# A change to a kernel

A Trainium2 kernel in Tile. Each change is traced through the code before it is run; then its result is given, and at the end why.

## The inputs

From the reference program:

~~~python
kernel_name = 'mk_pixart_resid_d2_seqx_r4_76b3ec'
~~~

The reference program's inputs, by name, type and shape:

~~~text
x: float32 [1, 2048, 256]
ctx_1024: float32 [1, 1601, 256]
condB_tau: float32 [1]
fside_BxS2_0: float32 [1, 1601]
condB_pt: float32 [1]
_lenS2: int32 [1]
L0_xcond_Wq: float32 [256, 256]
L0_xcond_bq: float32 [256]
L0_xcond_Wk: float32 [256, 256]
L0_xcond_bk: float32 [256]
L0_xcond_Wv: float32 [256, 256]
L0_xcond_bv: float32 [256]
L0_xcond_Wo: float32 [256, 256]
L0_xcond_bo: float32 [256]
L0_ffn_router_w: float32 [8, 256]
L0_ffn_router_b: float32 [8]
L0_ffn_expert_w: float32 [8, 256, 256]
L0_ffn_expert_b: float32 [8, 256]
L1_xcond_W_a: float32 [256, 256]
L1_xcond_W_c: float32 [256, 512]
L1_ffn_slot_init: float32 [64, 256]
L1_ffn_w1: float32 [512, 128]
L1_ffn_b1: float32 [128]
L1_ffn_w2: float32 [128, 64]
L1_ffn_b2: float32 [64]
L1_ffn_tau: float32 [1]
L1_ffn_Wih: float32 [768, 256]
L1_ffn_Whh: float32 [768, 256]
L1_ffn_bih: float32 [768]
L1_ffn_bhh: float32 [768]
L1_ffn_wq: float32 [256, 64]
L1_ffn_bq: float32 [64]
L1_ffn_wk: float32 [256, 64]
L1_ffn_bk: float32 [64]
L1_ffn_wv: float32 [256, 256]
L1_ffn_bv: float32 [256]
L1_ffn_ln_g: float32 [256]
L1_ffn_ln_b: float32 [256]
L1_ffn_wvp: float32 [256, 256]
L1_ffn_bvp: float32 [256]
L1_ffn_wo: float32 [256, 256]
L1_ffn_bo: float32 [256]
~~~

## The kernel

This version passes the check below. Parts that the changes do not touch are left out, as marked.

~~~python
from contextlib import ExitStack
import numpy as np
import concourse.bass as bass
import concourse.tile as tile
from concourse import mybir
from concourse.masks import make_identity
from concourse._compat import with_exitstack
F32 = mybir.dt.float32
F32R = mybir.dt.float32r
BF16 = mybir.dt.bfloat16
I32 = mybir.dt.int32
AF = mybir.ActivationFunctionType
ALU = mybir.AluOpType
AX = mybir.AxisListType
PSUM = bass.MemoryType.PSUM
P = 128
T = 2048
D = 256
S = 1601
NT = T // P
LB = 512
NLB = T // LB
TPB = LB // P
NS = (S + P - 1) // P
H = 16
E = D // H
HP = 32
NG = 4
NE = 8
NSLOT = 64
NW = 64
NK = NW + 1
EPS = 1e-5
HR, W = 64, 3
ROW_OFF, ROW_SHIFT = W * E, W * E + 2
NROW = 3 * E + 4
VW = E + 1
SP = 1608
CH = SP // 4
DP = 13
PADDED = -3e38
def srows(i):
    return min(P, S - i * P)
@with_exitstack
# ... lines 45 to 51 stand in the diff
        n = src.shape[0] // rows
        t = pool.tile([rows, n, cols], F32, name=name + "_sb", **kw)
        (engine or nc.sync).dma_start(t, src.rearrange("(c p) n -> p c n", p=rows))
        return t
    def load_rows(pool, name, rows=P, engine=None):
        t = pool.tile([rows, a[name].shape[0]], F32, name=name + "_b")
        (engine or nc.gpsimd).dma_start(t, a[name].partition_broadcast(rows))
        return t
    ident = keep.tile([P, P], F32, name="ident")
    make_identity(nc, ident)
    mhalf = keep.tile([P, 4], F32, name="mhalf")
    nc.gpsimd.memset(mhalf, -0.5)
    def layer_norm_stats(src, n, rows=P):
        stats = work.tile([P, 4, 6], F32, name="ln_stats")
        mv = work.tile([P, 4, 2], F32, name="ln_mv")
        for i in range(n):
            nc.vector.bn_stats(stats[:rows, i, :], src[:, i, :])
        for i in range(n):
            nc.vector.bn_aggr(mv[:rows, i, :], stats[:rows, i, :])
        ve = work.tile([P, 4], F32, name="ln_ve")
        nc.vector.tensor_scalar_add(ve[:rows, :n], mv[:rows, :n, 1], EPS)
        rstd = work.tile([P, 4], F32, name="ln_rstd")
        nc.gpsimd.tensor_tensor(rstd[:rows, :n], ve[:rows, :n], mhalf[:rows, :n], ALU.pow)
        return mv, rstd
    def layer_norm_apply(src, dst, i, stats, rows=P):
        mv, rstd = stats
        nc.vector.tensor_scalar(
            dst[:, i, :], src[:, i, :], mv[:rows, i, 0:1], rstd[:rows, i : i + 1],
            ALU.subtract, ALU.mult,
        )
    def layer_norm(src, dst, n, rows=P):
        stats = layer_norm_stats(src, n, rows)
        for i in range(n):
            layer_norm_apply(src, dst, i, stats, rows)
    def transpose_block(xn, dst, ps_pool, tag):
        for c in range(2):
            ps = ps_pool.tile([P, LB], F32, tag=tag, name="tr_ps")
            for t in range(TPB):
                nc.tensor.transpose(
                    ps[:, t * P : (t + 1) * P], xn[:, t, c * P : (c + 1) * P], ident
                )
            if c == 0:
                nc.vector.tensor_copy(dst[:, c, :], ps)
            else:
                nc.scalar.copy(dst[:, c, :], ps)
    xnT = keep.tile([P, 2, LB], F32, name="xnT")
    ew = keep.tile([P, 2, NE * D], F32, name="expert_wT_sb")
    rw = keep.tile([P, 2, NE], F32, name="router_wT_sb")
    rb = keep.tile([P, NE], F32, name="router_b_b")
    eb = keep.tile([NE, D], F32, name="eb")
    rev = keep.tile([P, 1, NE], F32, name="rev")
    gate_0 = keep.tile([P, TPB, NE], F32, name="gate_0")
    def load_experts():
        nc.sync.dma_start(ew, a["expert_wT"].rearrange("(c p) n -> p c n", p=P))
        nc.sync.dma_start(rw, a["router_wT"].rearrange("(c p) n -> p c n", p=P))
        nc.sync.dma_start(rb, a["router_b"].partition_broadcast(P))
        nc.sync.dma_start(eb, a["expert_b"])
        rev_i = work.tile([P, 1, NE], I32, name="rev_i", bufs=1)
        nc.gpsimd.iota(rev_i, pattern=[[0, 1], [-1, NE]], base=NE, channel_multiplier=0)
        nc.vector.tensor_copy(rev, rev_i)
    def route(xT, ps, pool, gate):
        full = [P, TPB, NE]
        for t in range(TPB):
            for c in range(2):
                nc.tensor.matmul(
                    ps[:, t, :], xT[:, c, t * P : (t + 1) * P], rw[:, c, :],
                    start=c == 0, stop=c == 1,
                )
        lg = pool.tile(full, F32, name="r_lg")
        nc.vector.tensor_tensor(lg, ps, rb.unsqueeze(1).to_broadcast(full), ALU.add)
        mx = pool.tile([P, TPB, 1], F32, name="r_mx")
        nc.vector.tensor_reduce(mx, lg, AX.X, ALU.max)
        d = pool.tile(full, F32, name="r_d")
        nc.vector.tensor_tensor(d, lg, mx.to_broadcast(full), ALU.subtract)
# ... lines 126 to 132 left out
        at = pool.tile([P, TPB, 1], F32, name="r_at")
        nc.vector.tensor_reduce(at, d, AX.X, ALU.max)
        nc.vector.tensor_tensor(gate, d, at.to_broadcast(full), ALU.is_equal)
        nc.vector.tensor_tensor(gate, gate, w.to_broadcast(full), ALU.mult)
        yield
    with (
        tc.tile_pool(name="att", bufs=1) as att,
        tc.tile_pool(name="dram", bufs=1, space=bass.MemoryType.DRAM) as dram,
        tc.tile_pool(name="ps_s", bufs=2, space=PSUM) as ps_s,
        tc.tile_pool(name="ps_a", bufs=1, space=PSUM) as ps_a,
        tc.manual_schedule(),
    ):
        kt_all = att.tile([P, NG, 2, SP], F32R, name="kt")
        kt = [kt_all[:, g] for g in range(NG)]
        v = att.tile([P, NS, H * VW + HP - VW + 1], F32, name="v")
        nq = 3
        qt = [att.tile([P, 2, LB], F32R, name=f"qt{n}") for n in range(nq)]
        ql = [att.tile([P, 2, LB], F32R, name=f"ql{n}") for n in range(nq)]
        hi_lo = [att.tile([P, LB], F32R, name=f"q{w}") for w in ("hi", "lo")]
        kb_all = att.tile([P, NG, 2, SP], BF16, name="kb")
        kb = [kb_all[:, g] for g in range(NG)]
        qb = [att.tile([P, 2, LB], BF16, name=f"qb{n}") for n in range(2)]
        one_two = [att.tile([P, LB], BF16, name=f"qp{w}") for w in range(2)]
# ... lines 156 to 159 left out
        q_rows = [
            [
                [dram.tile([P * W, LB], t, name=f"q_rows{b}{n}{t == BF16:d}") for n in range(2)]
# ... lines 163 to 166 left out
        def store_rows(rows, at, t, span=slice(None)):
            dst = rows.rearrange("(p w) s -> p w s", w=W)[:, at, span]
            src = raw(t)[:, span].unsqueeze(1)
            nc.sync.dma_start(dst, src.to_broadcast([P, dst.shape[1], dst.shape[2]]))
        def head_rows(rows, g, h):
            n = 2 * E * W
            at = h * HR * W + (g % 2) * n
            return rows[at : at + n, :].rearrange("(l r) s -> r l s", l=2)
        def fetch_rows(dst, rows, g):
            for h in range(2):
                nc.sync.dma_start(
                    raw(dst[h * HR : h * HR + W * E]), head_rows(rows, g, h)
                )
        def two():
            return ps_s.tile([P, 2, LB], F32, tag="psc", name="s_ps")
        def small():
            return ps_a.tile([P, LB], F32, tag="pa1", name="a1_ps")
        def big():
            return ps_a.tile([P, 2, LB], F32, tag="pa2", name="a2_ps")
        def turn(ps, src, t, c, n=P):
            nc.tensor.transpose(ps[:, t * P : (t + 1) * P], src[:, t, c * P : c * P + n], ident)
        def largest(u, banks=(2, 1)):
# ... lines 189 to 191 left out
            def scores(n, i):
                if n == 0:
                    kept["mx"] = att.tile([P, 2, TPB, 4, 2], F32, name="mx", bufs=2)
                m = min(banks[i % 2], 64 - n)
                flat = kept["mx"].rearrange("p a t c h -> p (a t c h)")
                if banks[i % 2] == 1:
                    ps = small().unsqueeze(1)
                else:
                    ps = two() if i % 2 else big()
                for k in range(m):
                    h, c = (n + k) % 2, (n + k) // 2 % 4
                    t, pl = (n + k) // 8 % 4, (n + k) // 32
                    rows = slice(h * HR, h * HR + ROW_SHIFT)
                    nc.tensor.matmul(
                        ps[:, k, :CH], qb[u % 2][rows, pl, t * P : (t + 1) * P],
                        kb[g][rows, pl, c * CH : (c + 1) * CH], start=True, stop=True,
                    )
                nc.vector.tensor_reduce(flat[:, n : n + m], ps[:, :m, :CH], AX.X, ALU.max)
# ... lines 210 to 214 left out
            def least():
                mx = kept["mx"]
                neg = att.tile([P, 2, TPB, 2], F32, name="neg", bufs=2)
                nsp = kept["nsp"] = att.tile([P, TPB, 2, 2, 2], F32, name="nsp", bufs=2)
# ... lines 219 to 226 left out
            def turned():
                ps = small()
                nsp = kept["nsp"]
                nT = att.tile([8, LB], F32, name="nT")
                for t in range(TPB):
                    nc.tensor.transpose(
                        ps[:8, t * P : (t + 1) * P],
                        nsp[:, t].rearrange("p a h w -> p (a h w)"), ident,
                    )
                nc.scalar.copy(nT, ps[:8, :])
                for pl in range(2):
                    for h in range(2):
                        r = h * HR + ROW_SHIFT
                        nc.sync.dma_start(
                            raw(q[r : r + 2, pl, :]),
                            nT[(pl * 2 + h) * 2 : (pl * 2 + h) * 2 + 2, :],
                        )
            yield None, least
            yield None, turned
        def first_part(hi, ps, bias):
# ... lines 247 to 253 stand in the diff
            cols = att.tile([P, 7], F32, name="cols")
            d = proj.tile([P, DP], F32, name="d")
            def load_ctx(engine, half, c):
                s0, sn = half * 2 * CH, (2 * CH, S - 2 * CH)[half]
                engine.dma_start(ctxT[:, c, s0 : s0 + sn], ctxT_in[:, c, s0 : s0 + sn])
            def load_x(engine, lb):
                ts = slice(lb * TPB, (lb + 1) * TPB)
                engine.dma_start(x_sb[:, ts, :], x_in[:, ts, :])
            nc.scalar.dma_start(cols, a["cols"])
            wk = load(proj, "WkT_h", D)
            load_ctx(nc.scalar, 0, 1)
            load_ctx(nc.sync, 0, 0)
# ... lines 266 to 270 left out
            wv = load(proj, "WvT", D)
            bk, bq, bv = cols[:, 0:2], cols[:, 2:4], cols[:, 4:6]
            nc.gpsimd.memset(ctxT[:, :, S:], 0.0)
# ... lines 274 to 277 left out
            tau4 = proj.tile([P, 1], F32, name="tau4")
            nc.vector.tensor_scalar_mul(tau4, cols[:, 6:7], 0.25)
            nc.vector.tensor_scalar_mul(bk, bk, tau4)
            nc.vector.tensor_scalar_mul(wk, wk, tau4)
            pick = x_sb[:, 3 * TPB : 3 * TPB + 2, :].rearrange("p t d -> p (t d)")
            pick = pick.bitcast(BF16).rearrange("p (k l r) -> p k l r", k=4, l=2)
            nc.vector.memset(pick, 0.0)
            picked = pick.rearrange("p k l (h r) -> p k l h r", h=2)
            from_ident = ident.rearrange("p (h r) -> p h r", h=2)
            for k, ws in enumerate(((0, 1), (2,), (0, 2), (1,))):
                for w in ws:
                    for pl in range(2):
                        nc.vector.tensor_copy(
                            picked[:, k, pl, :, w : W * E : W],
                            from_ident[:, :, pl * E : (pl + 1) * E],
                        )
            pick_off = proj.tile([2, P], BF16, name="pick_off")
            nc.vector.memset(pick_off, 0.0)
            at_off = slice(ROW_OFF, ROW_OFF + 2)
            nc.vector.tensor_copy(
# ... lines 298 to 303 stand in the diff
            off_b = proj.tile([P, 2, DP], BF16, name="off_b")
            off_rows = [dram.tile([4, P * DP], F32, name="off_rows0"),
                        dram.tile([2, P * DP], BF16, name="off_rows1")]
            idle = ew.rearrange("p c n -> p (c n)")
            off_r = idle[:2, 2 * SP : 2 * SP + SP // 2].bitcast(BF16)
            def offsets():
                nc.vector.tensor_scalar_mul(d, d, 0.25)
                nc.vector.memset(raw(off_t), 1.0)
                for off in (off_b, off_t):
                    nc.vector.tensor_copy(off[:, 0, :], d)
                    nc.vector.tensor_tensor(off[:, 1, :], d, raw(off)[:, 0, :], ALU.subtract)
                for rows, off in zip(off_rows[::-1], (off_b, off_t)):
                    nc.sync.dma_start(rows.rearrange("w (p j) -> p w j", p=P), raw(off))
                nc.sync.dma_start(off_r, off_rows[1][:, :SP])
# ... lines 318 to 325 left out
            khi = proj.tile([P, SP], F32R, name="khi")
            klo = proj.tile([P, SP], F32R, name="klo")
            k1 = proj.tile([P, SP], BF16, name="k1")
            k2 = proj.tile([P, SP], BF16, name="k2")
            khi_of = khi, idle[:, 0:SP].bitcast(F32R)
            klo_of = klo, idle[:, SP : 2 * SP].bitcast(F32R)
            def keys(n, half, part, ps):
                s0 = (half * 2 + part) * CH
                for c in range(2):
                    nc.tensor.matmul(
                        ps[:, part, :CH], wk[:, c, n * P : (n + 1) * P],
                        ctxT[:, c, s0 : s0 + CH], start=c == 0, stop=c == 1,
                    )
            def pieces(t, half):
                return t[:, half * 2 * CH : (half + 1) * 2 * CH].rearrange(
                    "p (k s) -> p k s", k=2
                )
            def first_keys(n, half, ps, hi):
                first_part(pieces(hi, half), ps[:, :, :CH], bk[:, n : n + 1])
            def second_keys(n, half, ps, hi, lo):
                second_part(
                    pieces(lo, half), pieces(hi, half), ps[:, :, :CH], bk[:, n : n + 1]
                )
            def store_search_keys(n, span=slice(None)):
                store_rows(k_rows[n], slice(0, 2), k1, span)
                store_rows(k_rows[n], slice(2, 3), k2, span)
            def fetch_search_keys(g):
                fetch_rows(kb[g], k_rows[g // 2], g)
            def spread(g):
                hi, lo = khi_of[g // 2], klo_of[g // 2]
                for w, t in ((1, hi), (2, hi), (0, lo)):
                    for h in range(2):
                        for pl in range(2):
                            f = h * HR + (2 * (g % 2) + pl) * E
                            nc.sync.dma_start(
# ... lines 361 to 381 stand in the diff
                def stats():
                    rstd_of.append(layer_norm_stats(xb, TPB))
                yield stats
                for half in range(2):
                    def norm(half=half):
                        for t in range(half * 2, half * 2 + 2):
                            layer_norm_apply(xb, xn, t, rstd_of[0])
                    yield norm
                for c in range(2):
                    def turned(c=c):
                        ps = small()
                        for t in range(TPB):
                            turn(ps, xn, t, c)
                        nc.scalar.copy(xnT[:, c, :], ps)
                    yield turned
                for n in range(2):
                    def project(n=n):
                        ps = small()
                        for c in range(2):
                            nc.tensor.matmul(
                                ps, wq[:, c, n * P : (n + 1) * P], xnT[:, c, :],
# ... lines 403 to 410 stand in the diff
                        for t in (one_two, hi_lo):
                            second_part(t[1], t[0], ps, b)
                        store_queries(lb, n)
                    yield project
            def store_queries(lb, n):
                search, rows = q_rows[1][lb % 2][n], q_rows[0][lb % 2][n]
                store_rows(search, slice(0, W, 2), one_two[0])
# ... lines 418 to 423 stand in the diff
                    s0 = (half * 2 + part) * CH
                    for k, t in enumerate((k1, k2)):
                        nc.tensor.matmul(
                            ps[:, part, :CH], pick[:, k, pl, :], t[:, s0 : s0 + CH],
                            start=k == 0, stop=False,
                        )
                    nc.tensor.matmul(
                        ps[:, part, :CH], pick_off, off_r[:, s0 : s0 + CH],
                        start=False, stop=True,
                    )
                dst = pieces(kb[0][:, pl, :], half)
                if scalar:
                    nc.scalar.copy(dst, ps[:, :, :CH])
                else:
                    nc.vector.tensor_copy(dst, ps[:, :, :CH])
            kept_q = []
            def pick_queries(ps, b):
                first_part(one_two[0], ps, b)
                second_part(one_two[1], one_two[0], ps, b)
                kept_q.append((ps, b))
                pick_keys(1, 0, True)
                to = big()
                for pl in range(2):
                    for k in range(2):
                        nc.tensor.matmul(
                            to[:, pl, :], pick[:, 2 + k, pl, :], one_two[k],
                            start=k == 0, stop=k == 1,
                        )
                nc.scalar.activation(qb[0][:, 0, :], to[:, 0, :], AF.Identity, bias=ones)
                nc.vector.tensor_scalar_add(qb[0][:, 1, :], to[:, 1, :], ones)
            def residual(lb):
                for t in range(lb * TPB, (lb + 1) * TPB):
                    nc.gpsimd.tensor_tensor(x_sb[:, t, :], x_sb[:, t, :], bo, ALU.add)
# ... lines 457 to 459 left out
            def fill(u):
# ... lines 461 to 463 left out
                for h in range(2):
                    src = head_rows(rows, g, h).rearrange("(e w) l s -> e w l s", w=W)
                    nc.sync.dma_start(
                        raw(ql[u % nq][h * HR : h * HR + W * E : W]), src[:, W - 1]
# ... lines 468 to 472 left out
            ps_of = [two() for _ in range(2)]
            for part in range(2):
                keys(0, 0, part, ps_of[0])
            first_keys(0, 0, ps_of[0], k1)
            second_keys(0, 0, ps_of[0], k1, k2)
            for part in range(2):
                keys(0, 1, part, ps_of[1])
            first[1]()
            first[2]()
            first_keys(0, 1, ps_of[1], k1)
            second_keys(0, 1, ps_of[1], k1, k2)
            store_search_keys(0)
            first[3]()
            first[4]()
            pick_keys(0, 0, False)
            first_keys(0, 0, ps_of[0], khi)
            second_keys(0, 0, ps_of[0], khi, klo)
            first[5]()
# ... lines 491 to 500 stand in the diff
                fetch_offsets(off_rows[0], kt_all, 0, 1)
                fetch_offsets(off_rows[1], kb_all, 1, NG)
                fill_search(1)
                fetch_search_keys(1)
                fill(1)
                spread(1)
                fetch_offsets(off_rows[0], kt_all, 1, NG)
# ... lines 508 to 532 stand in the diff
                for g in (2, 3):
# ... lines 534 to 544 stand in the diff
            fill_search(2)
            load_x(nc.sync, 1)
        with (
            tc.tile_pool(name="att2", bufs=2) as att2,
            tc.tile_pool(name="esp", bufs=5) as esp,
            tc.tile_pool(name="ps_o", bufs=1, space=PSUM) as ps_o,
        ):
            nat_of = {}
            wo = load(att2, "WoT", D, bufs=1)
            bo = att2.tile([P, D], F32, name="bo", bufs=1)
            nc.sync.dma_start(bo, a["bo"].partition_broadcast(P))
            def bias():
                bvr = att2.tile([P, 2, P], F32, tag="osb", name="bvr")
                for c in range(2):
                    nc.vector.tensor_copy(bvr[:, c, :], bv[:, c : c + 1].to_broadcast([P, P]))
                ps = small()
# ... lines 561 to 568 left out
            LEAD, PER, NSL = 6, 22, 2 * NS
# ... lines 570 to 573 left out
            def finish(u, acc):
                lb, g = divmod(u, NG)
                osb = att2.tile([P, TPB, P], F32, name="osb")
                nc.scalar.copy(osb.rearrange("p t q -> p (t q)"), acc)
                if g == 0:
                    nat_of[lb] = att2.tile([P, TPB, D], F32, name="nat", bufs=1)
                nat = nat_of[lb]
                def rows():
                    ps = small()
# ... lines 583 to 586 left out
                    nc.vector.reciprocal(rec, ps[:, :, :, E : E + 1])
                    nc.vector.tensor_tensor(
                        nat[:, :, g * NG * E : (g + 1) * NG * E].rearrange(
                            "p t (j r) -> p t j r", r=E
                        ),
                        ps[:, :, :, 0:E], rec.to_broadcast([P, TPB, NG, E]), ALU.mult,
# ... lines 593 to 596 left out
                aT = att2.tile([P, 2, LB], F32, name="aT", bufs=1)
                for c in range(2):
                    def turned(c=c):
                        ps = small()
                        for t in range(TPB):
                            turn(ps, nat, t, c)
                        nc.scalar.copy(aT[:, c, :], ps)
                    yield turned
                for half in range(2):
                    def out_half(half=half):
                        ps = small().rearrange("p (t d) -> p t d", t=2)
                        for tt in range(2):
                            t = half * 2 + tt
# ... lines 610 to 614 left out
                        xs = x_sb[:, lb * TPB + half * 2 : lb * TPB + half * 2 + 2, :]
                        nc.vector.tensor_tensor(xs, xs, ps, ALU.add)
                    yield out_half
            def block_0():
                steps = list(block(0))[:5]
                routed = []
                def begin():
                    ps = small()[:, : TPB * NE].rearrange("p (t e) -> p t e", e=NE)
                    routed.append(route(xnT, ps, att2, gate_0))
                    next(routed[0])
                return steps + [begin, lambda: next(routed[0])]
            def weigh(u, i, acc, es):
                n = srows(i)
                for j in range(NG):
                    h = (u % NG) * NG + j
                    nc.tensor.matmul(
                        acc[HP * j : HP * (j + 1), :], v[:n, i, h * VW : h * VW + HP],
                        es[j // 2][:n, j % 2, :], start=i == 0, stop=i == NS - 1,
                    )
                if i == NS - 1:
# ... lines 635 to 637 left out
            for u in range(NU):
                acc = None
                for i in range(NS):
                    if (u, i) == (0, 1):
                        later.append(bias)
# ... lines 643 to 648 left out
                    if u % NG == 0 and i == 2 and u // NG + 1 < NLB:
                        later.extend(block(u // NG + 1))
                        later.append(lambda lb=u // NG + 1: residual(lb))
                    n = srows(i)
                    es = []
                    for pl in range(2):
                        slot = (u * NS + i) * 2 + pl
                        one = two_banks = None
                        ready = later and slot >= free
                        if done < due(slot) and ahead and not (ready and done + 1 > due(slot)):
# ... lines 659 to 665 left out
                        if pl == 0 and two_banks:
                            two_banks()
                        ps = two()
                        for k, q in enumerate((qt, ql)):
                            for h in range(2):
                                rows = slice(h * HR, h * HR + NROW)
                                nc.tensor.matmul(
                                    ps[:n, h, :], kt[u % NG][rows, pl, i * P : i * P + n],
                                    q[u % nq][rows, pl, :], start=k == 0, stop=k == 1,
                                )
                        e = esp.tile([P, 2, LB], F32, name="es")
                        nc.scalar.activation(e[:n], ps[:n], AF.Exp)
                        es.append(e)
                        if pl == 1:
# ... lines 680 to 686 left out
                            shift.pop(0)()
                        elif ready and (not two_banks or slot > free or len(later) > 6):
                            later.pop(0)()
                            free = slot + (2 if len(later) > 3 else 3)
                    if i == 0:
                        acc = ps_o.tile([P, LB], F32, tag="po", name="acc")
                    before = (u, i, acc, es)
                if u + nq < NU:
                    assert u % NG != 1 or len(later) < 2, (u, len(later))
                    fill(u + nq)
                    fill_search(u + nq)
            weigh(*before)
            while later:
                later.pop(0)()
    late = ctx.enter_context(tc.tile_pool(name="late", bufs=1))
    moe = ctx.enter_context(tc.tile_pool(name="moe", bufs=2))
    slot = ctx.enter_context(tc.tile_pool(name="slot", bufs=1))
    y_pool = ctx.enter_context(tc.tile_pool(name="ps_y", bufs=3, space=PSUM))
    ps_pool = ctx.enter_context(tc.tile_pool(name="ps", bufs=4, space=PSUM))
    si_pool = ctx.enter_context(tc.tile_pool(name="ps_si", bufs=1, space=PSUM))
    ctx.enter_context(tc.manual_schedule())
    def bank(shape, name):
        return ps_pool.tile(shape, F32, tag="ps", name=name)
    ctx_sb = late.tile([P, NS, D], F32, name="ctx_sb")
    nfull = S // P
    nc.sync.dma_start(
        ctx_sb[:, :nfull, :], a["ctx"][: nfull * P, :].rearrange("(i p) d -> p i d", p=P)
    )
    nc.sync.dma_start(ctx_sb[: S - nfull * P, nfull, :], a["ctx"][nfull * P :, :])
    wa = load(late, "W_aT", D)
    wc = load(late, "W_cT", D)
    sT = load(late, "slotT", NSLOT)
# ... lines 719 to 723 left out
    wsk = load(late, "wk", D // 4)
    wsv = load(late, "wv", D)
    wvp = load(late, "wvp", D)
    wout = load(late, "wo", D)
    slen_i = late.tile([P, 1], I32, name="slen_i")
# ... lines 729 to 735 left out
    nc.gpsimd.dma_start(s_nat, a["slot"])
# ... lines 737 to 748 left out
    def normed(lb, xn, xT):
        xb = x_sb[:, lb * TPB : (lb + 1) * TPB, :]
        stats = layer_norm_stats(xb, TPB)
        yield
        for t in range(TPB):
            layer_norm_apply(xb, xn, t, stats)
        yield
        for c in range(2):
            ps = bank([P, LB], "tr_ps")
            for t in range(TPB):
                nc.tensor.transpose(
                    ps[:, t * P : (t + 1) * P], xn[:, t, c * P : (c + 1) * P], ident
                )
            nc.scalar.copy(xT[:, c, :], ps)
            yield
    turned_of, gate_of = {0: xnT}, {0: gate_0}
    def turned_gate(lb):
        gate = gate_of[lb]
        ps = bank([NE, LB], "g_ps")
        for t in range(TPB):
            nc.tensor.transpose(ps[:, t * P : (t + 1) * P], gate[:, t, :], ident)
        gT = moe.tile([NE, LB], F32, name="gT")
        nc.scalar.copy(gT, ps)
        return gT
    def front(lb):
        xn = moe.tile([P, TPB, D], F32, name="xn2")
        xT = moe.tile([P, 2, LB], F32, name="xT2")
        yield from normed(lb, xn, xT)
        turned_of[lb] = xT
        ps = bank([P, TPB, NE], "r_ps")
        gate_of[lb] = moe.tile([P, TPB, NE], F32, name="r_gate")
        yield from route(xT, ps, moe, gate_of[lb])
    def experts(lb):
        xT, gate = turned_of[lb], gate_of[lb]
        xb = x_sb[:, lb * TPB : (lb + 1) * TPB, :]
        gT = None
        for t in range(TPB):
            tok = slice(t * P, (t + 1) * P)
            for pair in range(NE // 2):
# ... lines 788 to 803 left out
            if t % 2:
                ps = y_pool.tile([P, 2, D], F32, tag="y", name="eb_ps")
                for k in range(2):
                    tok = slice((t - 1 + k) * P, (t + k) * P)
# ... lines 808 to 811 left out
    def window():
# ... lines 813 to 816 left out
        hi = late.tile([P, 1], F32, name="hi")
        nc.vector.tensor_scalar(hi, pt, 16.0, slen, ALU.add, ALU.min)
# ... lines 819 to 821 left out
        base_i = late.tile([P, 1], I32, name="base_i")
        nc.vector.tensor_copy(base_i, base)
        nc.vector.tensor_copy(base, base_i)
        at_i = late.tile([NW, 1], I32, name="at_i")
        nc.gpsimd.iota(at_i, pattern=[[0, 1]], base=0, channel_multiplier=1)
        at = late.tile([NW, 1], F32, name="at")
        nc.vector.tensor_copy(at, at_i)
        nc.vector.tensor_tensor(at, at, base[:NW, :], ALU.add)
        nc.vector.tensor_copy(at_i, at)
        ew_w = late.tile([NW, D], F32, name="ew_w")
        nc.gpsimd.indirect_dma_start(
            ew_w, None, a["ctx"], bass.IndirectOffsetOnAxis(ap=at_i, axis=0)
        )
        yield
        def in_window(pos, n, name):
            t = late.tile([P, n], F32, name=name)
            nc.vector.tensor_scalar(t, pos, lo, None, ALU.is_ge)
            nc.vector.scalar_tensor_tensor(t, pos, hi, t, ALU.is_le, ALU.mult)
# ... lines 840 to 846 left out
        posr_i = late.tile([P, NW], I32, name="posr_i")
# ... lines 848 to 860 left out
        row_i = late.tile([P, NS], I32, name="row_i")
        nc.gpsimd.iota(row_i, pattern=[[P, NS]], base=0, channel_multiplier=1)
        row = late.tile([P, NS], F32, name="row")
        nc.vector.tensor_copy(row, row_i)
        ins = in_window(row, NS, "ins")
        gs = gauss(row, NS, "gs")
# ... lines 867 to 873 left out
        ps = bank([P, 2, NW], "eT_ps")
        for c in range(2):
            nc.tensor.transpose(ps[:, c, :], ew_w[:, c * P : (c + 1) * P], ident[:NW, :NW])
# ... lines 877 to 880 left out
        ps = bank([1, D], "out_ps")
        for i in range(NS):
            n = srows(i)
            nc.tensor.matmul(
                ps, gs[:n, i : i + 1], ctx_sb[:n, i, :], start=i == 0, stop=i == NS - 1
# ... lines 886 to 889 left out
        ps = bank([P, 2], "oT_ps")
# ... lines 891 to 897 left out
        ps = bank([P, 2, NW], "m_ps")
# ... lines 899 to 908 left out
        ps = bank([NK, D], "ew_ps")
# ... lines 910 to 915 left out
    def windowed(lb):
        xb = x_sb[:, lb * TPB : (lb + 1) * TPB, :]
        full = [P, TPB, NK]
        xn = moe.tile([P, TPB, D], F32, name="xn3")
        xT = moe.tile([P, 2, LB], F32, name="xT3")
        yield from normed(lb, xn, xT)
        m, neg, nout, evw = ready["window"]
        ps = bank(full, "s3_ps")
# ... lines 924 to 942 left out
        ps = bank([NK, LB], "t3_ps")
        for t in range(TPB):
            nc.tensor.transpose(ps[:, t * P : (t + 1) * P], sc[:, t, :], ident)
        scT = moe.tile([NK, LB], F32, name="scT")
        nc.scalar.copy(scT, ps)
        yield
        for half in range(2):
            ps = bank([P, 2, D], "o3_ps")
            for tt in range(2):
                tok = slice((half * 2 + tt) * P, (half * 2 + tt + 1) * P)
# ... lines 953 to 960 left out
            xs = xb[:, half * 2 : half * 2 + 2, :]
            nc.gpsimd.tensor_tensor(xs, xs, th, ALU.add)
            yield
    xn4 = slot.tile([P, NT, D + 1], F32, name="xn4")
    nc.gpsimd.memset(xn4[:, :, D : D + 1], 1.0)
    aT = slot.tile([NSLOT + 1, T], F32, name="aT4")
    psi = si_pool.tile([NSLOT, D + 1], F32, name="si_ps")
    hidden = {}
    def slots():
        smT = slot.tile([P, 2, 1], F32, name="smT")
# ... lines 971 to 976 left out
        ps = bank([P, 1], "b1_ps")
# ... lines 978 to 981 left out
        brz = slot.tile([NSLOT, 2 * D], F32, name="brz")
        nc.vector.tensor_tensor(brz, bih[:, 0 : 2 * D], bhh[:, 0 : 2 * D], ALU.add)
        ps = bank([NSLOT, 2 * D], "rz_ps")
# ... lines 985 to 990 left out
        hn = slot.tile([NSLOT, D], F32, name="hn")
        ps = bank([NSLOT, D], "hn_ps")
# ... lines 993 to 999 left out
    def weights(lb):
        tl = slice(lb * TPB, (lb + 1) * TPB)
        full = [P, TPB, NSLOT]
        xb = xn4[:, tl, 0:D]
        xT = moe.tile([P, 2, LB], F32, name="xT4")
        yield from normed(lb, xb, xT)
        ps = bank([P, LB], "h_ps")
        for c in range(2):
            nc.tensor.matmul(ps, w1[:, c, :], xT[:, c, :], start=c == 0, stop=c == 1)
        hT = moe.tile([P, LB], F32, name="hT")
        nc.scalar.activation(hT, ps, AF.Gelu, bias=b1)
        yield
        ps = bank(full, "l_ps")
# ... lines 1013 to 1021 left out
        rest = moe.tile(full, F32, name="rest")
        for t in range(TPB):
            nc.vector.max(mx8[:, t, :], lg[:, t, :])
            nc.vector.match_replace(rest[:, t, :], mx8[:, t, :], lg[:, t, :], -3e38)
        yield
        nc.vector.tensor_tensor(rest, rest, lg, ALU.not_equal)
# ... lines 1028 to 1032 left out
        nc.vector.tensor_tensor(lg, lg, rest, ALU.mult)
# ... lines 1034 to 1043 left out
        ps = bank([NSLOT + 1, LB], "at_ps")
        for t in range(TPB):
            nc.tensor.transpose(ps[:, t * P : (t + 1) * P], alpha[:, t, :], ident)
        nc.scalar.copy(aT[:, lb * LB : (lb + 1) * LB], ps)
# ... lines 1048 to 1059 left out
    for lb in range(NLB):
        beside = [front(lb + 1) if lb + 1 < NLB else None]
        if lb == 0:
            beside += [after(window(), slots())]
        else:
            beside += [windowed(lb - 1), weights(lb - 2) if lb > 1 else None]
        beside = in_turn(*beside)
        for n, _ in enumerate(experts(lb)):
            for _ in range(1 if n % 2 == 0 else 2):
                next(beside, None)
        for _ in beside:
            pass
    for _ in in_turn(windowed(NLB - 1), weights(NLB - 2)):
        pass
    for _ in weights(NLB - 1):
        pass
    den = slot.tile([NSLOT, 1], F32, name="den")
    nc.vector.tensor_scalar_add(den, psi[:, D : D + 1], 1e-8)
    nc.vector.reciprocal(den, den)
    si = slot.tile([NSLOT, D], F32, name="si")
    nc.vector.tensor_scalar_mul(si, psi[:, 0:D], den)
    def turned(src, name):
        ps = bank([P, 2, NSLOT], name + "_ps")
        for c in range(2):
            nc.tensor.transpose(
                ps[:, c, :], src[:, c * P : (c + 1) * P], ident[:NSLOT, :NSLOT]
            )
        t = slot.tile([P, 2, NSLOT], F32, name=name)
        nc.vector.tensor_copy(t, ps)
        return t
    siT = turned(si, "siT")
    brz, hn = hidden["gates"]
    psz = bank([NSLOT, 2 * D], "rz_ps")
    psn = bank([NSLOT, D], "in_ps")
    for ps, span in ((psz, slice(0, 2 * D)), (psn, slice(2 * D, 3 * D))):
        for c in range(2):
            nc.tensor.matmul(
                ps, siT[:, c, :], wih[:, c, span], start=c == 0, stop=c == 1
            )
    rz = slot.tile([NSLOT, 2 * D], F32, name="rz")
    nc.vector.tensor_tensor(rz, brz, psz, ALU.add)
    nc.scalar.activation(rz, rz, AF.Sigmoid)
    bn = slot.tile([NSLOT, D], F32, name="bn")
    nc.vector.tensor_tensor(bn, psn, bih[:, 2 * D : 3 * D], ALU.add)
    nc.vector.tensor_tensor(hn, hn, rz[:, 0:D], ALU.mult)
    nc.vector.tensor_tensor(hn, hn, bn, ALU.add)
    nc.scalar.activation(hn, hn, AF.Tanh)
    sn = slot.tile([NSLOT, D], F32, name="sn")
    nc.vector.tensor_tensor(sn, s_nat, hn, ALU.subtract)
    nc.vector.tensor_tensor(sn, sn, rz[:, D : 2 * D], ALU.mult)
    nc.vector.tensor_tensor(sn, sn, hn, ALU.add)
    snT = turned(sn, "snT")
    qk = []
    for wt, b, name in ((wsq, bsq, "q4"), (wsk, bsk, "k4")):
        ps = bank([NSLOT, NSLOT], name + "_ps")
        for c in range(2):
            nc.tensor.matmul(ps, wt[:, c, :], snT[:, c, :], start=c == 0, stop=c == 1)
        t = slot.tile([NSLOT, NSLOT], F32, name=name)
        nc.vector.tensor_scalar_add(t, ps, b)
        qk.append(t)
# ... lines 1120 to 1122 left out
    v4 = slot.tile([NSLOT, D], F32, name="v4")
    nc.vector.tensor_tensor(v4, psv, bsv, ALU.add)
    ps = bank([NSLOT, NSLOT], "qk_ps")
    nc.tensor.matmul(ps, qk[0], qk[1], start=True, stop=True)
    nmx = slot.tile([NSLOT, 1], F32, name="nmx4")
    nc.vector.tensor_reduce(nmx, ps, AX.X, ALU.max, negate=True)
    scale = float((D // 4) ** -0.5)
    nc.vector.tensor_scalar_mul(nmx, nmx, scale)
    pa = slot.tile([NSLOT, NSLOT], F32, name="pa4")
    ssum = slot.tile([NSLOT, 1], F32, name="ssum")
    nc.scalar.activation(pa, ps, AF.Exp, bias=nmx, scale=scale, accum_out=ssum)
    nc.vector.reciprocal(ssum, ssum)
    nc.vector.tensor_scalar_mul(pa, pa, ssum)
    ps = bank([NSLOT, NSLOT], "pt_ps")
    nc.tensor.transpose(ps, pa, ident[:NSLOT, :NSLOT])
    paT = slot.tile([NSLOT, NSLOT], F32, name="paT")
    nc.vector.tensor_copy(paT, ps)
    ps = bank([NSLOT, D], "sc_ps")
    nc.tensor.matmul(ps, paT, v4, start=True, stop=True)
    y = slot.tile([NSLOT, 1, D], F32, name="y4")
# ... lines 1143 to 1148 left out
    ps = bank([NSLOT, D], "sv_ps")
    for c in range(2):
        nc.tensor.matmul(ps, yT[:, c, :], wvp[:, c, :], start=c == 0, stop=c == 1)
    sv = slot.tile([NSLOT, D], F32, name="sv")
    nc.vector.tensor_tensor(sv, ps, bvp, ALU.add)
    svT = turned(sv, "svT")
    ps = bank([NSLOT, D], "s2_ps")
# ... lines 1156 to 1159 left out
    for t2 in range(NT // 2):
        ps = bank([P, 2, D], "f_ps")
# ... lines 1162 to 1166 left out
        o = moe.tile([P, 2, D], F32, name="o", bufs=3)
        tl = slice(t2 * 2, t2 * 2 + 2)
        nc.vector.tensor_tensor(o, x_sb[:, tl, :], ps, ALU.add)
        nc.sync.dma_start(o_out[:, tl, :], o)
def lay_out(i):
    c = np.ascontiguousarray
    def heads(wT):
        n = wT.shape[0]
        return wT.reshape(n, 2, 4, 2, E).transpose(0, 1, 3, 2, 4).reshape(n, D)
# ... lines 1176 to 1183 left out
    got = {
        "x": i["x"][0],
        "ctx": i["ctx_1024"][0],
        "ctxT": i["ctx_1024"][0].T,
# ... lines 1188 to 1198 left out
        "expert_wT": i["L0_ffn_expert_w"].transpose(2, 0, 1).reshape(D, NE * D),
# ... lines 1200 to 1202 left out
        "slot": i[f + "slot_init"],
# ... lines 1204 to 1215 left out
        "wk": i[f + "wk"],
        "bsk": i[f + "bk"][:, None],
        "wv": i[f + "wv"],
# ... lines 1219 to 1242 left out
~~~

## The check

Each version is built for the chip and then run in the instruction-level simulator with its race detector on. The run must end, and the outputs must be finite and agree with the reference within bounds. A version can fail by a data race, a semaphore race, a deadlock, NaN or inf, wrong values, a read of memory that it has not written, or a refusal by the build. The simulator fills memory that was never written with NaN and refuses most reads of bytes that still belong to an earlier tile. Tile gives a tile its slot at its first write; tiles of one tag take their slots in the order in which the code first writes them, while other ready work may be reordered; a deadlock over slots is found when the kernel is built. The race detector takes semaphore waits and drains, with what follows from them, as order. Queue order serves between TensorE's matmuls and transposes, except in the row-tile case below; on another engine it does not order a compute instruction's write after an earlier compute instruction's read, whatever the distance. It also counts as data races, when nothing orders them, two engines on one PSUM bank and 32-partition quadrant, reads included; two matmuls from different row tiles of one tiling mode into one bank and quadrant; and two Pool instructions in which different Q7 cores both read or both write the same 16 partitions, the cores being counted from each operand's start partition. A wait on an engine's compute instruction covers its earlier compute instructions. Most reads of SBUF or PSUM bytes last written under another tensor's name are refused, padding included.

## Change 1, to the kernel above

~~~diff
--- before.py
+++ after.py
@@ -45,7 +45,7 @@
 def body(ctx: ExitStack, tc: tile.TileContext, a: dict, out: bass.AP):
     nc = tc.nc
     keep = ctx.enter_context(tc.tile_pool(name="keep", bufs=1))
-    work = ctx.enter_context(tc.tile_pool(name="work", bufs=4))
+    work = ctx.enter_context(tc.tile_pool(name="work", bufs=2))
     x_sb = keep.tile([P, NT, D], F32, name="x_sb")
     def load(pool, name, cols, engine=None, rows=P, **kw):
         src = a[name]
@@ -247,7 +247,10 @@
             nc.scalar.activation(hi, ps, AF.Identity, bias=bias)
         def second_part(lo, hi, ps, bias):
             nc.vector.scalar_tensor_tensor(lo, ps, bias, raw(hi), ALU.add, ALU.subtract)
-        with tc.tile_pool(name="proj", bufs=1) as proj:
+        with (
+            tc.tile_pool(name="proj", bufs=1) as proj,
+            tc.tile_pool(name="ps_x", bufs=1, space=PSUM) as ps_x,
+        ):
             ctxT = proj.tile([P, 2, SP], F32, name="ctxT")
             ctxT_in = a["ctxT"].rearrange("(c p) s -> p c s", p=P)
             x_in = a["x"].rearrange("(t p) d -> p t d", p=P)
@@ -298,6 +301,13 @@
                 pick_off.rearrange("p (h r) -> p h r", h=2)[:, :, at_off],
                 ident[:2, :2].unsqueeze(1).to_broadcast([2, 2, 2]),
             )
+            units = x_sb[:, 3 * TPB + 2, :]
+            less_f = proj.tile([P, P], F32R, name="less_f")
+            less_b = units[:, 0 : P // 2].bitcast(BF16)
+            more_b = units[:, P // 2 : P].bitcast(BF16)
+            nc.vector.tensor_scalar_mul(less_f, ident, -1.0)
+            nc.vector.tensor_scalar_mul(less_b, ident, -1.0)
+            nc.vector.tensor_copy(more_b, ident)
             ones = proj.tile([P, 1], F32, name="ones")
             nc.vector.tensor_reduce(ones, from_ident[:, :, at_off], AX.XY, ALU.add)
             off_t = proj.tile([P, 4, DP], F32R, name="off_t")
@@ -361,21 +371,18 @@
                                 raw(kt[g][h * HR + w : h * HR + W * E : W, pl, :]),
                                 raw(t[f : f + E, :]),
                             )
-            def values(i0, i1):
-                ps = two()
-                for i in range(i0, i1):
-                    n = srows(i)
-                    for c in range(2):
-                        nc.tensor.matmul(
-                            ps[:n, i - i0, :D], ctxT[:, c, i * P : i * P + n], wv[:, c, :],
-                            start=c == 0, stop=c == 1,
-                        )
-                for i in range(i0, i1):
-                    n = srows(i)
-                    nc.scalar.copy(
-                        v[:n, i, : H * VW].rearrange("p (h r) -> p h r", r=VW)[:, :, :E],
-                        ps[:n, i - i0, :D].rearrange("p (h r) -> p h r", r=E),
-                    )
+            def values(i):
+                ps = single()
+                n = srows(i)
+                for c in range(2):
+                    nc.tensor.matmul(
+                        ps[:n, :D], ctxT[:, c, i * P : i * P + n], wv[:, c, :],
+                        start=c == 0, stop=c == 1,
+                    )
+                nc.scalar.copy(
+                    v[:n, i, : H * VW].rearrange("p (h r) -> p h r", r=VW)[:, :, :E],
+                    ps[:n, :D].rearrange("p (h r) -> p h r", r=E),
+                )
             def block(lb):
                 xb = x_sb[:, lb * TPB : (lb + 1) * TPB, :]
                 rstd_of = []
@@ -403,8 +410,8 @@
                                 start=c == 0, stop=c == 1,
                             )
                         b = bq[:, n : n + 1]
-                        if lb == 0 and n == 0:
-                            pick_queries(ps, b)
+                        if lb == 0:
+                            (all_parts if n else pick_queries)(ps, b)
                             return
                         for t in (one_two, hi_lo):
                             first_part(t[0], ps, b)
@@ -418,6 +425,34 @@
                 store_rows(search, slice(1, 2), one_two[1])
                 store_rows(rows, slice(0, 2), hi_lo[0])
                 store_rows(rows, slice(2, 3), hi_lo[1])
+            def take(ps, weights, part, stop=True):
+                nc.tensor.matmul(
+                    ps, weights, part, start=False, stop=stop, skip_group_check=True
+                )
+            def all_parts(ps, b):
+                for t in (one_two, hi_lo):
+                    first_part(t[0], ps, b)
+                take(ps, less_b, one_two[0])
+                first_part(one_two[1], ps, b)
+                take(ps, more_b, one_two[0], False)
+                take(ps, less_f, hi_lo[0])
+                first_part(hi_lo[1], ps, b)
+                store_queries(0, 1)
+            turns = []
+            def single():
+                turns.append(0)
+                if len(turns) % 2:
+                    return ps_x.tile([P, LB], F32, tag="px", name="x_ps")
+                return small()
+            def pick_piece(c, pl):
+                ps = single()[:, :CH]
+                s0 = c * CH
+                for k, t in enumerate((k1, k2)):
+                    nc.tensor.matmul(
+                        ps, pick[:, k, pl, :], t[:, s0 : s0 + CH], start=k == 0, stop=False
+                    )
+                nc.tensor.matmul(ps, pick_off, off_r[:, s0 : s0 + CH], start=False, stop=True)
+                nc.scalar.copy(kb[0][:, pl, s0 : s0 + CH], ps)
             def pick_keys(half, pl, scalar):
                 ps = big()
                 for part in range(2):
@@ -491,10 +526,14 @@
             def rest_of_first():
                 first_part(hi_lo[0], *kept_q[0])
                 first_keys(0, 1, ps_of[1], khi)
+                take(kept_q[0][0], less_f, hi_lo[0])
+                first_part(hi_lo[1], *kept_q[0])
+                store_queries(0, 0)
             def seconds_of_first():
-                second_part(hi_lo[1], hi_lo[0], *kept_q[0])
-                store_queries(0, 0)
-                second_keys(0, 1, ps_of[1], khi, klo)
+                for part in range(2):
+                    s0 = (2 + part) * CH
+                    take(ps_of[1][:, part, :CH], less_f, khi[:, s0 : s0 + CH])
+                first_keys(0, 1, ps_of[1], klo)
                 spread(0)
             def fetch_first():
                 fill(0)
@@ -508,25 +547,29 @@
             rest = [
                 rest_of_first,
                 seconds_of_first,
-                lambda: pick_keys(0, 1, True),
-                lambda: pick_keys(1, 1, True),
+                *(lambda c=c: pick_piece(c, 1) for c in range(4)),
                 fetch_first,
                 first[6],
             ]
-            def other_keys(half):
-                ps_of[half] = two()
-                keys(1, half, 0, ps_of[half])
-            def more_keys(half):
-                keys(1, half, 1, ps_of[half])
+            kept_k = {}
+            def other_keys(c):
+                ps = kept_k[c] = single()[:, :CH]
+                s0 = c * CH
+                for k in range(2):
+                    nc.tensor.matmul(
+                        ps, wk[:, k, P : 2 * P], ctxT[:, k, s0 : s0 + CH],
+                        start=k == 0, stop=k == 1,
+                    )
+                at, b = slice(s0, s0 + CH), bk[:, 1:2]
                 for hi in (k1, khi_of[1]):
-                    first_keys(1, half, ps_of[half], hi)
-            for half in range(2):
-                rest += [
-                    lambda h=half: other_keys(h),
-                    lambda h=half: more_keys(h),
-                    lambda h=half: second_keys(1, h, ps_of[h], k1, k2),
-                    lambda h=half: second_keys(1, h, ps_of[h], khi_of[1], klo_of[1]),
-                ]
+                    first_part(hi[:, at], ps, b)
+                second_part(klo_of[1][:, at], khi_of[1][:, at], ps, b)
+            def other_parts(c):
+                ps, b, at = kept_k[c], bk[:, 1:2], slice(c * CH, (c + 1) * CH)
+                take(ps, less_b, k1[:, at])
+                first_part(k2[:, at], ps, b)
+            for c in range(4):
+                rest += [lambda c=c: other_keys(c), lambda c=c: other_parts(c)]
             def spread_others():
                 store_search_keys(1)
                 fill(2)
@@ -534,11 +577,11 @@
                     spread(g)
                     fetch_search_keys(g)
             rest.append(spread_others)
-            rest += [lambda i=i: values(i, min(i + 2, NS)) for i in range(0, NS, 2)]
+            rest += [lambda i=i: values(i) for i in range(NS)]
             steps = list(largest(0, (2, 2)))
             for n, (_, step) in enumerate(steps):
                 step()
-                if n % 3 and rest:
+                if rest:
                     rest.pop(0)()
             for step in rest:
                 step()
~~~

### Trace

1. Hunks in order.
 - `work` pool goes from `bufs=4` to `bufs=2`: tags `ln_stats`, `ln_mv`, `ln_ve`, `ln_rstd`.
 - New PSUM pool `ps_x`, one bank, beside `proj`.
 - `less_f` (F32R, 512 B) in `proj`; `less_b` and `more_b` in `x_sb` tile 14.
 - `values` handles one row tile and uses `single()` instead of `two()`.
 - `project` for lb 0 goes to `pick_queries` or `all_parts`.
 - New `take`, `all_parts`, `single`, `pick_piece`.
 - `rest_of_first` and `seconds_of_first` form the lows through an accumulating matmul.
 - `other_keys` and `other_parts` work per 402-column piece.
 - The loop pops `rest` after every step.

2. PSUM space. `ps_s` is 2×2 banks, `ps_a` is 1+2, `ps_x` is 1: total 8 of 8. `ps_x` closes with `proj`, before `ps_o` opens. It fits.

3. SBUF in bytes per partition, at the `proj` phase, with small tiles rounded to 32.
 - keep: 16384 + 512 + 32 + 4096 + 16384 + 64 + 32 + 1024 + 32 + 128 = 38688.
 - work: 2×192 + 32 = 416.
 - att, visible tiles: kt 51456, v 14976, qt and ql 24576, q hi/lo 4096, kb 25728, qb 4096, qp 2048, nT 2048, mx/neg/nsp 896, cols 32 = 129952.
 - proj, with `wq` of att: ctxT 12864, three weights 6144, khi/klo/k1/k2 19296, small ones 672, less_f 512 = 39488.
 - xn 4096, its declaration left out.
 The sum is 212640 against about 208 KiB, with about 200 left. At `bufs=4` it would be 213024, so the first hunk plausibly pays for `less_f`. Some declarations are left out, so the total is not closed exactly; nothing printed overflows.

4. Is `take` legal and does it add? `keys` ends with `start=c == 0` in the same bank and columns, so the written bits are set over those 402 columns on all quadrants; no other group opens there before the take. As the Trainium skill's PSUM page says, a matmul without the first flag adds where the bit is set. Weights and moving operand are both F32R or both bf16, output fp32, at most 512 columns. -1 times a rounded high part is exact, so `ps - hi + bias` gives the low part within fp32 rounding. In `all_parts`, `more_b` restores the bf16 high before `less_f` subtracts the other. Values hold.

5. Who writes the units? `tensor_scalar_mul(less_b, ident, -1.0)` and `tensor_copy(more_b, ident)` write words 0–63 and 64–127 of tile 14; `pick` occupies tiles 12 and 13. No overlap. The printed `load_x(nc.sync, 1)` touches tiles 4–7. The load of tiles 12–15 is in left-out lines; it is the same tensor, so Tile tracks it.

6. Does `ps_of[1]` survive until `seconds_of_first`? Steps: step 0 `big()`, then `rest_of_first`; step 1 `two()` takes the slot of `ps_of[0]`, whose last reader, `second_keys(0, 0, ..., klo)`, is behind; then `seconds_of_first` finishes `ps_of[1]`; step 3 takes that slot or the one of step 1. Closed.

7. The single bank `pa1`. The `kept_q` tile is last read in `rest_of_first` (pop 0). `pick_piece` pops 2–5 use px, pa1, px, pa1. Pop 6 fetches, pop 7 is `first[6]` with `small()`. Pops 8–15 alternate `other_keys(c)` and `other_parts(c)`: c=0 px, c=1 pa1, c=2 px, c=3 pa1, each finished before the next. Could `turned` of `largest` request pa1 between a pair? `rest` has 2+4+2+8+1+13 = 30 entries, while at two scores per step the 64 scores take 32 steps before `least` and `turned`. All pops precede it. No cycle.

8. Readers of k1 and k2. `pick_piece` reads n=0 keys for c = 0..3 at pops 2–5, before `other_keys` overwrites k1 at pop 8. `store_search_keys(1)` at pop 16 comes after all four pieces. `off_r` starts at word 3216 of `idle`, past `klo_of[1]` (1608–3215). kb[0] plane 1 is complete at pop 5 and first read at score 32, step 16. `values(12)` has n=65 and D=256 columns. Nothing fails.

9. Now `bufs=2` on `work`. `layer_norm_stats` writes `ln_mv` and `ln_rstd`; `layer_norm_apply` reads both: `mv[:rows, i, 0:1], rstd[:rows, i : i + 1]`. Neither slot is free until the last apply. In `normed` the two are separated: `stats = layer_norm_stats(xb, TPB)`, `yield`, then the four applies. How many normed generators can be between the two at once?

10. In the attention phase only one block is in flight: its `stats` step, then its `norm` steps. Two slots suffice. In the late phase, by hand:
 - lb=0: `front(1)` beside `after(window(), slots())`: one user.
 - lb=1: `front(2)`, `windowed(0)`, weights None: two users, two slots. It passes.
 - lb=2: `front(3)`, `windowed(1)`, `weights(0)`: three users. Each reaches `yield from normed` before any yield of its own.

11. `beside = in_turn(*beside)` is driven by `next(beside, None)`. The body of `in_turn` is left out; its name, against `after` for the sequential case, and its use to run three chains beside the experts, say one step from each in rotation. The first round at lb=2 then issues stats of front(3) (mv slot 0), of windowed(1) (slot 1), of weights(0) (a third `ln_mv`). The third needs slot 0, released by the applies of front(3), which are in round two.

12. Can the applies run earlier? The phase is under `ctx.enter_context(tc.manual_schedule())`, which holds written order, and the stats and applies are all `nc.vector` instructions. The Trainium skill's TensorE page has VectorE's queue as strict FIFO. So the third `bn_aggr` waits at the head of the Vector queue for applies behind it. That is a cycle over slots. `ln_stats` is free after its aggregate and is not the blocker; `ln_mv` is met first. With four slots, three live sets fit.

13. Weighing. The matmul-based splitting, banks and ordering in the attention phase close on printed lines. The fault is the pool cut: three `ln_mv` sets live at lb=2 with two slots, on every run if `in_turn` rotates. The build should find it before simulation. The residual doubt is the unseen body of `in_turn` and how strictly `manual_schedule` holds the order. The forecast is a slot deadlock found when the kernel is built.

Verdict before the run: it deadlocks (chance of passing: 14 in 100).

### Result

The version deadlocked.

~~~text
DeadlockException: Deadlock detected!
Tile ln_mv_8118 (needed by I-8123, InstBNStatsAggregate from kernel.py::70) is waiting for a slot of tag 'ln_mv' (without tag= or offset=, a tile's tag is its name) of pool 'work' (bufs=2); all of that tag's slots are held by ln_mv_8082, ln_mv_8103.
If the tiles on a line above must be live at the same time, raise bufs= for their tag or give some of them another tag.
  line 1282, in kernel: with tile.TileContext(nc) as tc:
~~~

## Trying a fix

Steps 9 to 12 found it: `ln_mv_8082` and `ln_mv_8103` hold both slots of `work`, so the aggregate I-8123 cannot write `ln_mv_8118`. `ln_rstd` lives as long. Three slots for these two tags serve three chains and keep the pool's cut.

~~~diff
--- before.py
+++ after.py
@@ -64,5 +64,5 @@
     def layer_norm_stats(src, n, rows=P):
         stats = work.tile([P, 4, 6], F32, name="ln_stats")
-        mv = work.tile([P, 4, 2], F32, name="ln_mv")
+        mv = work.tile([P, 4, 2], F32, name="ln_mv", bufs=3)
         for i in range(n):
             nc.vector.bn_stats(stats[:rows, i, :], src[:, i, :])
@@ -71,5 +71,5 @@
         ve = work.tile([P, 4], F32, name="ln_ve")
         nc.vector.tensor_scalar_add(ve[:rows, :n], mv[:rows, :n, 1], EPS)
-        rstd = work.tile([P, 4], F32, name="ln_rstd")
+        rstd = work.tile([P, 4], F32, name="ln_rstd", bufs=3)
         nc.gpsimd.tensor_tensor(rstd[:rows, :n], ve[:rows, :n], mhalf[:rows, :n], ALU.pow)
         return mv, rstd
~~~

At most three `normed` chains run side by side, so three slots let every statistics step finish before its applies. `ln_stats` and `ln_ve` are read out inside that step and need only two. The patch adds 64 bytes per partition against the about 200 that step 3 estimates, with left-out tiles uncertain. The deadlock may have hidden a race or wrong values in the new matmul-based splitting; this is the larger doubt. Chance of passing: 80 in 100.

The patched version passed the check.

The run confirms that three slots for `ln_mv` and `ln_rstd` break the slot cycle with the rest of change 1 kept, though the patched version was not run on a chip. It cures the fault without added order and gives up 64 bytes of the saving. `ln_rstd` was not tested alone, so its extra slot is not proven necessary. Dropping the `yield` after `layer_norm_stats` in `normed` would be another place to mend.

## Why change 1 failed

The deciding rule comes from the message: tiles of one tag that must be live at the same time may not outnumber its slots. It decides here because the applies that would free a slot are written after the waiting aggregate. Before the change, `tc.tile_pool(name="work", bufs=4)` gave `ln_mv` and the pool's other layer-norm tags four slots each, which hold the three sets that `front`, `windowed` and `weights` keep across a `yield`.

On a chip. The build stops while the instructions are being ordered, so no program exists and nothing reaches a chip.

The trace in hindsight. The forecast was right and by the true cause; steps 9 to 12 decided it. One statement in step 12 is false: the stats are not all `nc.vector` instructions, since `layer_norm_stats` writes `ln_rstd` with `nc.gpsimd.tensor_tensor`. The writes of `ln_mv` and the applies that free it are on Vector, so the cycle stands.

Recounted: 212640 bytes, about 200 left, 213024 with four slots, 8 banks, 30 entries of `rest` against 32 score steps. Step 3's total rests partly on left-out declarations.

Step 11 inferred the rotation from the name `in_turn`, whose body is left out; the message, with two holders and a third waiting aggregate, bears it out. Step 10 gives lb=0 "one user" although most of `window` and `slots` is left out, so that count is unconfirmed.

The pass supports the attention-phase findings of steps 4 to 8, whose lines the patched version leaves alone.

To carry over. When a shared pool's `bufs` is cut to win space in one phase, count in every phase that uses the pool how many interleaved generators hold a tile of each tag across a `yield`, at the loop trip where most of them run together.
